# A change to a kernel

A Trainium2 kernel in raw Bass. Each change is traced through the code before it is run; then its result is given, and at the end why.

## The inputs

From the reference program:

~~~python
kernel_name = 'mk_conv_seq_d2_conv_nhwc768_r4_cd877f'
~~~

The reference program's inputs, by name, type and shape:

~~~text
x: float32 [8, 16, 16, 192]
L0_conv_qkv_w: float32 [192, 576]
L0_conv_qkv_b: float32 [576]
L0_conv_proj_w: float32 [192, 192]
L0_conv_proj_b: float32 [192]
L0_conv_rel_pos_h: float32 [27, 16]
L0_conv_rel_pos_w: float32 [27, 16]
L0_conv_norm1_w: float32 [192]
L0_conv_norm1_b: float32 [192]
L0_conv_norm2_w: float32 [192]
L0_conv_norm2_b: float32 [192]
L0_conv_fc1_w: float32 [192, 768]
L0_conv_fc1_b: float32 [768]
L0_conv_fc2_w: float32 [768, 192]
L0_conv_fc2_b: float32 [192]
L1_conv_wq: float32 [192, 576]
L1_conv_bq: float32 [576]
L1_conv_wk: float32 [192, 576]
L1_conv_bk: float32 [576]
L1_conv_wv: float32 [192, 576]
L1_conv_bv: float32 [576]
L1_conv_rel_pos_0: float32 [31, 48]
L1_conv_rel_pos_1: float32 [31, 48]
L1_conv_wo: float32 [576, 192]
L1_conv_bo: float32 [192]
L1_conv_ln1_scale: float32 [192]
L1_conv_ln1_offset: float32 [192]
L1_conv_ln2_scale: float32 [192]
L1_conv_ln2_offset: float32 [192]
L1_conv_w1: float32 [192, 768]
L1_conv_b1: float32 [768]
L1_conv_w2: float32 [768, 192]
L1_conv_b2: float32 [192]
~~~

## The kernel

This version passes the check below. Parts that the changes do not touch are left out, as marked.

~~~python
from contextlib import ExitStack
import numpy as np
import concourse.bass as bass
from concourse import mybir
F32 = mybir.dt.float32
F32R = mybir.dt.float32r
ALU = mybir.AluOpType
ACT = mybir.ActivationFunctionType
AX = mybir.AxisListType
P = 128
B, H, W, C = 8, 16, 16, 192
T = H * W
NT = T // P
CH = C // 2
MLP = 4 * C
NM = MLP // P
EPS = 1e-5
HEADS = 12
WS = 14
D0 = C // HEADS
D1 = 48
GH0 = CH // D0
NPAIR = HEADS // 2
N0 = WS * WS
HT0 = N0 // 2
NREM = T - N0
# ... lines 27 to 29 left out
K0ROWS = D0 + 2 * WS
# ... lines 31 to 36 left out
class Img:
# ... lines 38 to 47 left out
    def parity(self):
# ... lines 49 to 71 left out
def build(nc, a, out):
    with ExitStack() as ctx:
# ... lines 74 to 82 left out
        bank = [ctx.enter_context(nc.psum_tensor(f"bank{i}", [P, 512], F32)) for i in range(8)]
        S_BANK, PT_BANK, O_BANK, G_BANK = bank[0:3], bank[3:5], bank[5], bank[6:8]
        Y_BANK = O_BANK
        x_all = sb("x_all", [P, B * NT, C])
# ... lines 87 to 89 left out
        early_sizes = {"KP0": NPAIR * N0, "QR0_0": NPAIR * RPAD, "QR0_1": NPAIR * RPAD, "KR0_0": NPAIR * NREM,
                       "KR0_1": NPAIR * NREM, "V0_0": 2 * HEADS * 32, "V0_1": 2 * HEADS * 32,
                       "VR0_0": HEADS * 32, "VR0_1": HEADS * 32,
                       "relw_h0": WS * GH0 * WS, "relw_w0": WS * GH0 * WS}
        early = lent("early", [P, sum(early_sizes.values())])
        late_shapes = {"fc1_0": (CH, 2, MLP), "fc1_1": (CH, 2, MLP),
                       "wq1": (CH, 2, HEADS * D1), "wk1": (CH, 2, HEADS * D1), "wv1": (CH, 2, HEADS * D1)}
# ... lines 97 to 99 left out
        def carve(rows, name, *shape):
            at = sum(list(early_sizes.values())[:list(early_sizes).index(name)])
            view = early[0:rows, at:at + early_sizes[name]]
            letters = "abc"[:len(shape)]
            return view.rearrange(f"p ({' '.join(letters)}) -> p {' '.join(letters)}", **dict(zip(letters, shape)))
        wqkv0 = sb("wqkv0", [CH, 2, 3 * C])
        wproj0 = sb("wproj0", [P, 3, C])
        fc1w, fc1_low = zip(*(whole_and_low(f"fc1w{l}", [CH, 2, MLP]) for l in range(2)))
        fc2w = [sb(f"fc2w{l}", [P, NM, C]) for l in range(2)]
        wq1, wq1_low = whole_and_low("wq1", [CH, 2, HEADS * D1])
        wk1, wk1_low = whole_and_low("wk1", [CH, 2, HEADS * D1])
        wv1, wv1_low = whole_and_low("wv1", [CH, 2, HEADS * D1])
        wo1 = sb("wo1", [P, NPAIR, C])
# ... lines 113 to 116 left out
        kpad0 = sb("kpad0", [HALF + D0, NPAIR])
# ... lines 118 to 122 left out
        obias = [sb(f"obias{l}", [P, C]) for l in range(2)]
        fc2b = [sb(f"fc2b{l}", [P, C]) for l in range(2)]
# ... lines 125 to 130 left out
        relw = [carve(CH, "relw_h0", WS, GH0, WS), carve(CH, "relw_w0", WS, GH0, WS)] + relw1
# ... lines 132 to 142 left out
        xhat = sb("xhat", [P, NT, C])
# ... lines 144 to 146 left out
        xbias = sb("xbias", [P, NT, C])
        QK = [sb(f"QK_{i}", [P, 2 * HEADS, T]) for i in range(2)]
        Q1 = [qk[0:K1ROWS, 0:HEADS, :] for qk in QK]
        K1 = [qk[0:K1ROWS, HEADS:2 * HEADS, :] for qk in QK]
        Q0 = [qk[:, 0:NPAIR, :] for qk in QK]
        K0 = [qk[:, NPAIR:HEADS, :] for qk in QK]
        dense = sb("dense", [CH, 2 * NPAIR, T])
        rel_dense = sb("rel_dense", [P, 3, T])
        QR0 = [carve(P, f"QR0_{i}", NPAIR, RPAD) for i in range(2)]
        KR0 = [carve(P, f"KR0_{i}", NPAIR, NREM) for i in range(2)]
        KP0 = carve(P, "KP0", NPAIR, N0)
        k_const, q_const = sb("k_const", [HALF, T]), sb("q_const", [HALF, T])
# ... lines 159 to 172 stand in the diff
            relnat.append(area[0:n, (16 + i) * P:(16 + i) * P + rep * d].rearrange("r (h d) -> r h d", d=d))
        nmax = sb("nmax", [P, 3, 2])
        esum = sb("esum", [P, 3, 2])
        rsum = sb("rsum", [P, 3, 2])
        Pb = [sb(f"Pb{i}", [P, 2, T]) for i in range(3)]
        ld_x0 = sem("ld_x0")
        ld_x = sem("ld_x")
        ld_norm = sem("ld_norm")
        ld_first = sem("ld_first")
        ld_w = sem("ld_w")
        ld_later = sem("ld_later")
# ... lines 184 to 189 left out
        zeroed_v = sem("zeroed_v")
# ... lines 191 to 219 left out
        first += [(qb0[:], col(qkvb, 2)), (kb0[:], col(qkvb, 2, C))]
        first += [(kpad0[HALF * j:HALF * j + D0, :], qkvb[C:2 * C].rearrange("(i j d) -> j d i", j=2, d=D0)[j])
# ... lines 222 to 239 left out
        for j in range(4):
            late.append((wproj0[32 * j:32 * j + D0, :, :],
                         a["L0_conv_proj_w"].rearrange("(q j d) n -> j d q n", j=4, d=D0)[j]))
            late.append((vb0[32 * j:32 * j + D0, :], qkvb[2 * C:].rearrange("(q j d) -> j d q", j=4, d=D0)[j]))
# ... lines 244 to 247 left out
        def per_head(v, heads=HEADS):
            return v.unsqueeze(1).broadcast_to([v.shape[0], heads, v.shape[1]])
        def at_remainder(tile, table, first):
            e, v = EDGE * WS, tile[K0ROWS:KR0ROWS, :].rearrange("p (r c) -> p r c", c=W)
            for lo, hi, r, c in ((0, e, slice(0, WS), slice(WS, W)), (e, 2 * e, slice(WS, H), slice(0, WS)),
                                 (2 * e, NREM, slice(WS, H), slice(WS, W))):
                yield (v[:, r, c], table[first:first + 3, lo:hi].rearrange("p (r c) -> p r c", c=c.stop - c.start))
        first_rows = [(KP0[at + D0:at + KR0ROWS], per_head(a["c_hotpad"], NPAIR)) for at in (0, HALF)]
        operand_rows = [(k_const[D0:K0ROWS, :], a["c_hot0"]), *at_remainder(k_const, a["c_hotrem"], 2 * WS),
# ... lines 257 to 292 left out
        class Mlp:
            def __init__(self, l, func, x_sem, done, last):
# ... lines 295 to 305 left out
                self.hbank = [S_BANK[0], S_BANK[1], PT_BANK[0], PT_BANK[1]]
            def act_weights(self, eng):
                whole, high, _ = fc1s[self.l]
                for half in (slice(0, MLP // 2), slice(MLP // 2, MLP)):
                    nc.scalar.copy(high[:, :, half], whole[:, :, half]).then_inc(self.whi, 1)
# ... lines 311 to 316 left out
            def pe_norm(self, eng, n):
                for c in range(2):
                    if n.counts(2, 0):
                        eng.wait_ge(self.xn[c], n.at(2, 0))
                    for t in range(NT):
                        eng.wait_ge(self.norm.xhat, n.at(NT, t + 1))
                        mm = nc.tensor.transpose(G_BANK[c][0:CH, t * P:(t + 1) * P],
                                                 xhat[:, t, c * CH:(c + 1) * CH], ident[:])
                    mm.then_inc(self.xt[c], 1)
            def act_norm(self, eng, n):
# ... lines 327 to 329 left out
                for dst in (xnT, xnH):
                    nc.scalar.activation(dst[:, 0, :], G_BANK[0][0:CH, 0:T], ACT.Identity,
                                         scale=lnw[2 * self.l + 1][:, 0:1], bias=lnb[2 * self.l + 1][:, 0:1])\
                      .then_inc(self.xn[0], 1)
            def dve_norm(self, eng, n):
# ... lines 335 to 337 left out
                for dst in (xnT, xnH):
                    nc.vector.tensor_scalar(dst[:, 1, :], G_BANK[1][0:CH, 0:T], lnw[2 * self.l + 1][:, 1:2],
# ... lines 340 to 343 left out
            def pe_up(self, eng, n):
                eng.wait_ge(self.xl, n.at(1, 1))
                for m in range(NM):
# ... lines 347 to 350 left out
                    for c in range(2):
                        for i, (w, x) in enumerate(three(fc1s[self.l], xns)):
                            mm = nc.tensor.matmul(self.hbank[(n.parity * NM + m) % 4][:, 0:T],
# ... lines 354 to 356 left out
            def act_up(self, eng, n):
                for m in range(NM):
# ... lines 359 to 361 left out
                    nc.scalar.activation(hT[n.parity][:, m, :], self.hbank[(n.parity * NM + m) % 4][:, 0:T],
                                         self.func, bias=fc1b[self.l][:, m:m + 1]).then_inc(self.g, 1)
            def pe_down(self, eng, n):
                ybank = (O_BANK, S_BANK[2])[n.parity]
# ... lines 366 to 368 left out
                for t in range(NT):
                    for m in range(NM):
                        mm = nc.tensor.matmul(ybank[:, t * C:(t + 1) * C], hT[n.parity][:, m, t * P:(t + 1) * P],
                                              fc2w[self.l][:, m, :], start=(m == 0), stop=(m == NM - 1))
                mm.then_inc(self.y, 1)
            def pool_back(self, eng, n):
# ... lines 375 to 378 left out
                nc.gpsimd.tensor_tensor(xbias[:], x_all[:, bass.ds(n.at(NT, 0), NT), :],
                                        fc2b[self.l][:].unsqueeze(1).broadcast_to([P, NT, C]),
                                        ALU.add).then_inc(self.xb, 1)
            def dve_down(self, eng, n):
                ybank = (O_BANK, S_BANK[2])[n.parity]
                eng.wait_ge(self.y, n.at(1, 1))
                eng.wait_ge(self.xb, n.at(1, 1))
                nc.vector.tensor_tensor(x_all[:, bass.ds(n.at(NT, 0), NT), :],
                                        ybank[:, 0:NT * C].rearrange("p (t c) -> p t c", t=NT), xbias[:],
# ... lines 388 to 467 left out
        class Attention:
            def __init__(self, l, x_before, done, units, pv_after):
                self.l, self.done, self.units = l, done, units
                self.norm = Norm(2 * l, x_before)
                self.NU = len(units)
                self.pv_after = pv_after
                tiles = [len(self.tiles(u)) for u in range(self.NU)]
                self.cum = [sum(tiles[:u]) for u in range(self.NU + 1)]
                self.NTL = self.cum[-1]
                self.pt_cum = [[sum(self.pt_engine(v) == e for v in range(u)) for u in range(self.NU + 1)]
                               for e in range(2)]
                s = f"a{l}_"
                self.s_rdy = sem(s + "scores")
# ... lines 481 to 492 left out
            def pe_scores(self, eng, n, u):
                used = self.cum[u - 2] if u >= 2 else self.cum[self.NU + u - 2] - self.NTL
                if n.counts(self.NTL, used):
                    eng.wait_ge(self.e_rdy, n.at(self.NTL, used))
                self.emit_scores(eng, n, u).then_inc(self.s_rdy, 1)
# ... lines 498 to 500 left out
            def dve_max(self, eng, n, u):
                eng.wait_ge(self.s_rdy, n.at(self.NU, u + 1))
# ... lines 503 to 505 left out
            def act_exp(self, eng, n, u):
                eng.wait_ge(self.m_rdy, n.at(self.NU, u + 1))
                if n.counts(self.NU, u - 2):
                    eng.wait_ge(self.t_rdy, n.at(self.NU, u - 2))
# ... lines 510 to 515 left out
            def dve_norm(self, eng, n, u):
                rows, _, keep = self.tiles(u)[0]
                k = len(self.tiles(u))
                eng.wait_ge(self.e_rdy, n.at(self.NTL, self.cum[u + 1]))
                nc.vector.reciprocal(rsum[0:rows, u % 3, 0:k], esum[0:rows, u % 3, 0:k]).then_inc(self.r_rdy, 1)
                eng.wait_ge(self.r_rdy, n.at(self.NU, u + 1))
# ... lines 522 to 524 left out
            def pe_probsT(self, eng, n, u):
                eng.wait_ge(self.p_rdy, n.at(self.NTL, self.cum[u + 1]))
                m, v = (n, u - 2) if u >= 2 else (n.prev(), self.NU + u - 2)
# ... lines 528 to 533 left out
            def pt_out(self, eng, n, u, copy):
                eng.wait_ge(self.t_rdy, n.at(self.NU, u + 1))
# ... lines 536 to 538 left out
                copy(*self.pt_views(u)).then_inc(self.pt[self.pt_engine(u)], 1)
# ... lines 540 to 542 left out
            def pe_transpose_x(self, eng, n):
                for c in range(2):
                    self.g_free(eng, n, c, 0)
                    for t in range(NT):
                        eng.wait_ge(self.norm.xhat, n.at(NT, t + 1))
                        mm = nc.tensor.transpose(G_BANK[c][0:CH, t * P:(t + 1) * P],
                                                 xhat[:, t, c * CH:(c + 1) * CH], ident[:])
                    mm.then_inc(self.g_rdy[c], 1)
            def act_xn(self, eng, n):
# ... lines 552 to 555 left out
                nc.scalar.activation(xnT[:, 0, :], G_BANK[0][0:CH, 0:T], ACT.Identity,
                                     scale=lnw[2 * self.l][:, 0:1], bias=lnb[2 * self.l][:, 0:1]).then_inc(self.g_out[0], 1)
            def dve_xn(self, eng, n):
# ... lines 559 to 562 left out
                nc.vector.tensor_scalar(xnT[:, 1, :], G_BANK[1][0:CH, 0:T], lnw[2 * self.l][:, 1:2],
# ... lines 564 to 571 left out
            def pool_xbias(self, eng, n):
# ... lines 573 to 578 left out
                nc.gpsimd.tensor_tensor(xbias[:], x_all[:, bass.ds(n.at(NT, 0), NT), :],
                                        obias[self.l][:].unsqueeze(1).broadcast_to([P, NT, C]),
                                        ALU.add).then_inc(self.xb, 1)
            def dve_back(self, eng, n):
                eng.wait_ge(self.y, n.at(1, 1))
                eng.wait_ge(self.xb, n.at(1, 1))
                nc.vector.tensor_tensor(x_all[:, bass.ds(n.at(NT, 0), NT), :],
                                        Y_BANK[:, 0:NT * C].rearrange("p (t c) -> p t c", t=NT), xbias[:],
                                        ALU.add).then_inc(self.done, 1)
            def run(self, eng, which, meanwhile=None, between={}, started=False, before_v=None, following=None):
                fronts = {"pe": self.pe_fronts, "act": self.act_fronts, "dve": self.dve_fronts}[which]
                slot = {"pe": self.pe_slot, "act": self.act_slot, "dve": self.dve_slot}[which]
                for k in sorted(fronts):
                    if started and k <= 2:
                        continue
                    if before_v and k == self.V_SLOT:
                        before_v(eng)
                    for f in fronts[k]:
                        f(eng, Img(0, 0))
                    if k in between:
                        between[k](eng)
# ... lines 600 to 606 stand in the diff
                        self.act_exp(eng, Img(0, 0), u)
                else:
                    for u in range(3):
                        self.dve_max(eng, Img(0, 0), u)
                    self.dve_norm(eng, Img(0, 0), 0)
                def step(n, has_prev, has_next):
                    def ahead(u, k):
                        if u + k < self.NU:
                            return n, u + k
                        return (n.next(), u + k - self.NU) if has_next else None
                    for u in range(self.NU):
                        slot(eng, n, u, has_prev, ahead)
# ... lines 619 to 637 left out
            def groups_at(self, n, u, has_prev):
                behind = u - self.VALUES_BEHIND
                if behind < 0:
                    return [(n.prev(), g) for g in self.pv_after.get(self.NU + behind, ())] if has_prev else []
                return [(n, g) for g in self.pv_after.get(behind, ())]
            def pe_slot(self, eng, n, u, has_prev, ahead):
                if ahead(u, 3):
                    self.pe_scores(eng, *ahead(u, 3))
                self.pe_probsT(eng, n, u)
                if u == 2 and ahead(self.NU - 1, 1):
# ... lines 648 to 652 left out
            def act_slot(self, eng, n, u, has_prev, ahead):
                if ahead(u, 2):
                    self.act_exp(eng, *ahead(u, 2))
                if self.pt_engine(u) == 0:
                    self.pt_out(eng, n, u, nc.scalar.copy)
                if u == 2 and ahead(self.NU - 1, 1):
# ... lines 659 to 661 left out
            def dve_slot(self, eng, n, u, has_prev, ahead):
                if ahead(u, 1):
                    self.dve_norm(eng, *ahead(u, 1))
                if self.pt_engine(u) == 1:
                    self.pt_out(eng, n, u, nc.vector.tensor_copy)
                if ahead(u, 3):
                    self.dve_max(eng, *ahead(u, 3))
                for m, g in self.groups_at(n, u, has_prev):
                    self.dve_ao(eng, m, g)
                if u == 1 and ahead(self.NU - 1, 1):
# ... lines 672 to 674 left out
            def run_pool(self, eng, following, started=False, before_front=None, after_front=None):
# ... lines 676 to 679 left out
                    self.norm.pool_rstd(eng, Img(0, 0))
                if before_front:
                    before_front(eng)
                self.pool_front(eng, Img(0, 0))
                if after_front:
                    after_front(eng)
                def step(n, has_prev, has_next):
                    if has_next:
                        front(n.next())
                    else:
                        following(eng)
# ... lines 691 to 696 stand in the diff
            VALUES_BEHIND = 1
            def pt_engine(self, u):
                return int(self.units[u][0] == "rem" or u % 6 == 3)
            def tiles(self, u):
                return [(P, N0, N0)] * 2 if self.units[u][0] == "main" else [(P, NREM + N0, NREM)]
            def emit_scores(self, eng, n, u):
                h = self.units[u][1]
                p = n.parity
                eng.wait_ge(self.gath, n.at(6, 6))
                land(eng, "pe")
                for keys, lo, hi in ((KR0[p], 0, NREM), (KP0, NREM, NREM + N0)):
                    for j in range(2):
                        rows = slice(HALF * j, HALF * (j + 1))
                        mm = nc.tensor.matmul(S_BANK[u % 3][rows, lo:hi], QR0[p][rows, h, :], keys[rows, h, :],
# ... lines 711 to 722 stand in the diff
                    eng.wait_ge(self.scat[i], n.at(16 * 2, 16 * 2))
                    eng.wait_ge(self.relscat[i], n.at(16 * 4, 16 * 4))
                for t in range(2):
                    for j in range(2):
                        rows = slice(HALF * j, HALF * (j + 1))
                        k = K0[p][rows, i, :].rearrange("k (r c) -> k r c", c=W)[:, 0:WS, 0:WS]
                        mm = nc.tensor.matmul(S_BANK[(u + j) % 3][:, t * N0:(t + 1) * N0],
# ... lines 730 to 741 stand in the diff
                    self.pe_values(eng, m, g)
                if u == self.VALUES_BEHIND and has_prev:
                    self.pe_back(eng, n.prev())
            def emit_probsT(self, eng, n, u):
                kind, h = self.units[u]
                pb, ptb = Pb[u % 3], PT_BANK[u % 2]
                if kind == "main":
                    for kc in range(2):
                        for t in range(2):
                            mm = nc.tensor.transpose(ptb[0:HT0, kc * T + t * P:kc * T + (t + 1) * P],
                                                     pb[:, t, kc * HT0:(kc + 1) * HT0], ident[:])
                    return mm
                return nc.tensor.transpose(ptb[0:NREM, 0:P], pb[:, 0, 0:NREM], ident[:])
            def pt_views(self, u):
                kind, h = self.units[u]
# ... lines 757 to 763 stand in the diff
                p = n.parity
                for e in range(2):
                    eng.wait_ge(self.pt[e], n.at(self.pt_cum[e][-1], self.pt_cum[e][6 * q + 6]))
                if q == 0 and n.counts(1, 0):
                    eng.wait_ge(self.done, n.at(1, 0))
                if n.counts(9, 3 * q):
                    eng.wait_ge(self.ao[0], n.at(9, 3 * q))
                if n.counts(3, q):
                    eng.wait_ge(self.ao[1], n.at(3, q))
                for kc in range(2):
                    for j in range(4):
                        nc.tensor.matmul(O_BANK[32 * j:32 * j + 32, 0:N0], V0[p][:, kc, 4 * q + j, :],
                                         PTm0[:, 4 * q + j, kc, :], start=(kc == 0), stop=(kc == 1))
                for j in range(4):
                    mm = nc.tensor.matmul(O_BANK[32 * j:32 * j + 32, N0:T], VR0[p][:, 4 * q + j, :],
                                          PTr0[:, 2 * q + j // 2, RPAD * (j % 2):RPAD * (j % 2) + NREM],
# ... lines 780 to 783 left out
            def act_ao(self, eng, n, q):
# ... lines 785 to 789 left out
                parts = ((ao[:, 0:WS, WS:W], N0, e), (ao[:, WS:H, 0:WS], N0 + e, e),
                         (ao[:, WS:H, WS:W], N0 + 2 * e, EDGE * EDGE))
                for dst, at, k in parts:
                    nc.scalar.copy(dst, O_BANK[:, at:at + k].rearrange("p (r c) -> p r c", c=dst.shape[2]))\
                      .then_inc(self.ao[0], 1)
            def dve_ao(self, eng, n, q):
# ... lines 796 to 799 left out
                nc.vector.tensor_copy(self.ao_view(q)[:, 0:WS, 0:WS],
                                      O_BANK[:, 0:N0].rearrange("p (r c) -> p r c", c=WS)).then_inc(self.ao[1], 1)
            def pe_back(self, eng, n):
# ... lines 803 to 806 left out
                for t in range(NT):
                    for q in range(3):
                        mm = nc.tensor.matmul(Y_BANK[:, t * C:(t + 1) * C], AO0[:, q, t * P:(t + 1) * P],
                                              wproj0[:, q, :], start=(q == 0), stop=(q == 2))
                mm.then_inc(self.y, 1)
            def xn_views(self, c):
                return (xm0[:, c, :].rearrange("p (r c) -> p r c", c=WS),
                        G_BANK[c][0:CH, 0:T].rearrange("p (r c) -> p r c", c=W)[:, 0:WS, 0:WS])
            def act_xn(self, eng, n):
# ... lines 816 to 821 left out
                super().act_xn(eng, n)
            def dve_xn(self, eng, n):
# ... lines 824 to 829 left out
                super().dve_xn(eng, n)
            def pe_qk(self, eng, n, g):
                self.xn_ready(eng, n)
                for b in range(2):
                    self.g_free(eng, n, b, 1 + g)
                    for c in range(2):
                        mm = nc.tensor.matmul(G_BANK[b][0:CH, 0:T], wqkv0[:, c, b * C + g * CH:b * C + (g + 1) * CH],
                                              xnT[:, c, :], start=(c == 0), stop=(c == 1))
                    mm.then_inc(self.g_rdy[b], 1)
            def act_q(self, eng, n, g):
# ... lines 840 to 846 left out
                nc.scalar.activation(self.qd[:, g, :], G_BANK[0][0:CH, 0:T], ACT.Identity,
                                     bias=qb0[:, g:g + 1]).then_inc(self.g_out[0], 1)
            def dve_k(self, eng, n, g):
# ... lines 850 to 854 left out
                nc.vector.tensor_scalar(self.kd[:, g, :], G_BANK[1][0:CH, 0:T], kb0[:, g:g + 1], D0 ** -0.5,
                                        ALU.add, ALU.mult).then_inc(self.g_out[1], 1)
            def pe_v(self, eng, n):
                for t in range(2):
                    self.g_free(eng, n, t, 4)
                    for c in range(2):
                        eng.wait_ge(self.xmain[c], n.at(1, 1))
                        mm = nc.tensor.matmul(G_BANK[t][0:HT0, 0:C], xm0[:, c, t * HT0:(t + 1) * HT0],
                                              wqkv0[:, c, 2 * C:3 * C], start=(c == 0), stop=(c == 1))
                    mm.then_inc(self.g_rdy[t], 1)
                self.g_free(eng, n, 0, 5)
                eng.wait_ge(self.xgath, n.at(3, 3))
                for c in range(2):
                    mm = nc.tensor.matmul(G_BANK[0][0:NREM, 0:C], xr0[:, c, :], wqkv0[:, c, 2 * C:3 * C],
                                          start=(c == 0), stop=(c == 1))
                mm.then_inc(self.g_rdy[0], 1)
            def act_v(self, eng, n):
                eng.wait_ge(self.g_rdy[0], n.at(6, 5))
                if n.counts(3, -3):
                    eng.wait_ge(self.pv, n.at(3, -3))
# ... lines 875 to 881 stand in the diff
                if n.counts(3, -3):
                    eng.wait_ge(self.pv, n.at(3, -3))
                nc.vector.tensor_copy(V0[n.parity][:, 1, :, 0:D0],
                                      G_BANK[1][0:HT0, 0:C].rearrange("p (h d) -> p h d", d=D0))\
                  .then_inc(self.g_out[1], 1)
            def pe_rel(self, eng, n, b):
                eng.wait_ge(self.g_out[0], n.at(6, 3))
                if isinstance(n.pair, int) and n.pair == 0:
                    eng.wait_ge(relw_h0_done, WS)
                    eng.wait_ge(relw_w0_done, WS)
                self.g_free(eng, n, b, 3)
                lines = G_BANK[b][0:GH0 * WS, :].rearrange("p (i x) -> p i x", i=H)
# ... lines 894 to 898 left out
            def dve_rel(self, eng, n):
# ... lines 900 to 904 left out
                nc.vector.tensor_copy(self.reld[0].rearrange("p g (r c) -> p g r c", c=W),
                                      G_BANK[1][0:m, :].rearrange("p (r g c) -> p g r c", g=2, c=W)).then_inc(self.g_out[1], 1)
            def act_rel(self, eng, n):
# ... lines 908 to 912 left out
                nc.scalar.copy(self.reld[1].rearrange("p g (r c) -> p g r c", c=W),
                               G_BANK[0][0:m, :].rearrange("p (c g r) -> p g r c", g=2, r=H)).then_inc(self.g_out[0], 1)
            def scatter_rel(self, eng, p, heads):
                for h in heads:
                    for i in range(2):
                        at = HALF * (h % 2) + D0 + i * WS
                        eng.dma_start(Q0[p][at:at + WS, h // 2:NPAIR:3, :],
                                      self.reld[i][h * WS:(h + 1) * WS, :, :]).then_inc(self.relscat[h // 2], 16)
            def sp(self, eng, after_first):
                def image(n):
                    p = n.parity
# ... lines 924 to 927 left out
                    if n.counts(self.NU, -self.NU):
                        eng.wait_ge(self.s_rdy, n.at(self.NU, -self.NU))
# ... lines 930 to 933 left out
                    for h in range(GH0):
                        at = HALF * (h % 2)
                        eng.dma_start(QK[p][at:at + D0, h // 2:2 * NPAIR:3, :],
                                      dense[h * D0:(h + 1) * D0, 0:4, :]).then_inc(self.scat[h // 2], 16)
# ... lines 938 to 948 left out
            def pool_front(self, eng, n):
                p, e = n.parity, EDGE * WS
# ... lines 951 to 954 left out
                cuts = ((0, e, slice(0, WS), slice(WS, W)), (e, 2 * e, slice(WS, H), slice(0, WS)),
                        (2 * e, NREM, slice(WS, H), slice(WS, W)))
# ... lines 957 to 964 left out
                if n.counts(self.NU, -self.NU):
                    eng.wait_ge(self.s_rdy, n.at(self.NU, -self.NU))
# ... lines 967 to 972 left out
            def setup(self):
                self.qd, self.kd = dense[:, 0:2, :], dense[:, 2:4, :]
                self.reld = [dense[0:GH0 * WS, 4 + 2 * i:6 + 2 * i, :] for i in range(2)]
                self.scat = [sem(f"a0_scatter{i}") for i in range(3)]
                self.relscat = [sem(f"a0_relscat{i}") for i in range(3)]
                self.gath = sem("a0_gather")
                self.xmain = [sem("a0_xm0"), sem("a0_xm1")]
                self.xgath = sem("a0_xgather")
                self.pe_fronts = {2: [self.pe_transpose_x], 3: each(self.pe_qk, (0,)), 4: each(self.pe_qk, (1,)),
                                  6: each(self.pe_rel, (1,)), 7: each(self.pe_rel, (0,)), 10: [self.pe_v]}
                self.act_fronts = {2: [self.act_xn], 3: each(self.act_q, (0,)), 4: each(self.act_q, (1,)),
                                   7: [self.act_rel], 10: [self.act_v]}
# ... lines 985 to 990 stand in the diff
            VALUES_BEHIND = 1
            def pt_engine(self, u):
                return u % 4 == 3
            def tiles(self, u):
                return [(P, T, T)] * 2
            def emit_scores(self, eng, n, u):
                p = n.parity
                if u == 0:
                    eng.wait_ge(self.scat, n.at(64, 64))
                    eng.wait_ge(self.relscat, n.at(64, 64))
                    eng.wait_ge(self.relscat_w, n.at(64, 64))
                for t in range(NT):
                    mm = nc.tensor.matmul(S_BANK[u % 3][:, t * T:(t + 1) * T], Q1[p][:, u, t * P:(t + 1) * P],
                                          K1[p][:, u, :], start=True, stop=True)
                return mm
            def emit_probsT(self, eng, n, u):
                for kc in range(2):
                    for t in range(NT):
                        mm = nc.tensor.transpose(PT_BANK[u % 2][:, kc * T + t * P:kc * T + (t + 1) * P],
                                                 Pb[u % 3][:, t, kc * P:(kc + 1) * P], ident[:])
                return mm
            def pt_views(self, u):
                return PT1[:, u % 4, :, :].rearrange("p k q -> p (k q)"), PT_BANK[u % 2][:, 0:2 * T]
            def pt_free(self, u):
                return NPAIR, u // 2 - 1
            def pe_values(self, eng, n, q):
                p = n.parity
# ... lines 1018 to 1028 left out
            def act_ao(self, eng, n, q):
# ... lines 1030 to 1032 left out
                nc.scalar.copy(AO1[:, q, :], O_BANK[:, 0:T]).then_inc(self.ao[0], 1)
            def dve_ao(self, eng, n, q):
                pass
            def pe_back(self, eng, n):
# ... lines 1037 to 1039 left out
                for t in range(NT):
                    for q in range(NPAIR):
                        mm = nc.tensor.matmul(Y_BANK[:, t * C:(t + 1) * C], AO1[:, q, t * P:(t + 1) * P],
                                              wo1[:, q, :], start=(q == 0), stop=(q == NPAIR - 1))
                mm.then_inc(self.y, 1)
            def act_xn(self, eng, n):
# ... lines 1046 to 1049 left out
                for dst, done in ((xnT, self.x_whole[0]), (xnH, self.g_out[0])):
                    nc.scalar.activation(dst[:, 0, :], G_BANK[0][0:CH, 0:T], ACT.Identity,
                                         scale=lnw[2][:, 0:1], bias=lnb[2][:, 0:1]).then_inc(done, 1)
            def dve_xn(self, eng, n):
# ... lines 1054 to 1057 left out
                for dst, done in ((xnT, self.x_whole[1]), (xnH, self.g_out[1])):
                    nc.vector.tensor_scalar(dst[:, 1, :], G_BANK[1][0:CH, 0:T], lnw[2][:, 1:2], lnb[2][:, 1:2],
# ... lines 1060 to 1064 left out
            def pe_qk(self, eng, n, g):
                eng.wait_ge(self.xl, n.at(1, 1))
                for b, w_parts in enumerate((wq1s, wk1s)):
                    self.g_free(eng, n, b, 1 + g)
                    for c in range(2):
                        for i, (w, x) in enumerate(three(w_parts, xns)):
                            mm = nc.tensor.matmul(G_BANK[b][0:CH, 0:T], w[:, c, g * CH:(g + 1) * CH], x[:, c, :],
                                                  start=(c == 0 and i == 0), stop=(c == 1 and i == 2))
                    mm.then_inc(self.g_rdy[b], 1)
            def act_q(self, eng, n, g):
# ... lines 1075 to 1080 left out
                nc.scalar.activation(self.qd[:, g, :], G_BANK[0][0:CH, 0:T], ACT.Identity,
                                     bias=qb1[:, g:g + 1]).then_inc(self.g_out[0], 1)
            def dve_k(self, eng, n, g):
# ... lines 1084 to 1087 left out
                nc.vector.tensor_scalar(self.kd[:, g, :], G_BANK[1][0:CH, 0:T], kb1[:, g:g + 1], D1 ** -0.5,
                                        ALU.add, ALU.mult).then_inc(self.g_out[1], 1)
            def pe_v(self, eng, n, t):
                half = HEADS * D1 // 2
                for b in range(2):
                    self.g_free(eng, n, b, 9 + t)
                    for c in range(2):
                        for i, (x, w) in enumerate(three(xns, wv1s)):
                            mm = nc.tensor.matmul(G_BANK[b][:, 0:half], x[:, c, t * P:(t + 1) * P],
# ... lines 1097 to 1099 left out
            def v_views(self, n, t, b):
                return (V1[n.parity][:, t, b * NPAIR:(b + 1) * NPAIR, 0:D1],
                        G_BANK[b][:, 0:HEADS * D1 // 2].rearrange("p (h d) -> p h d", d=D1))
            def act_v(self, eng, n, t):
# ... lines 1104 to 1106 left out
                nc.scalar.copy(*self.v_views(n, t, 0)).then_inc(self.g_out[0], 1)
# ... lines 1108 to 1112 left out
            def pe_rel(self, eng, n):
                eng.wait_ge(self.g_out[0], n.at(11, 7))
                for b in range(2):
                    self.g_free(eng, n, b, 7)
                    for i in range(8):
                        for s in range(4):
# ... lines 1119 to 1121 left out
                            mm = nc.tensor.matmul(G_BANK[b][32 * s:32 * s + 32, 48 * i:48 * i + 48],
# ... lines 1123 to 1125 left out
            def rel_views(self, b, s):
                rows = slice(64 * s, 64 * s + 64)
                src = G_BANK[b][rows, 0:8 * 48]
# ... lines 1129 to 1132 left out
            def act_rel(self, eng, n):
# ... lines 1134 to 1137 left out
                for s in range(2):
                    nc.scalar.copy(*self.rel_views(0, s)).then_inc(self.g_out[0], 1)
# ... lines 1140 to 1146 left out
            def sp(self, eng):
                def image(n):
                    p = n.parity
                    if n.counts(self.NU, -self.NU):
                        eng.wait_ge(self.s_rdy, n.at(self.NU, -self.NU))
# ... lines 1152 to 1154 left out
                    for j in range(2):
                        eng.dma_start(Q1[p][0:D1, j:HEADS:2, :], self.qd[D1 * j:D1 * (j + 1), :, :]).then_inc(self.scat, 16)
                    eng.wait_ge(self.g_out[1], n.at(11, 7))
                    land(eng, "sp")
                    for j in range(2):
                        eng.dma_start(K1[p][0:D1, j:HEADS:2, :], self.kd[D1 * j:D1 * (j + 1), :, :]).then_inc(self.scat, 16)
# ... lines 1161 to 1169 left out
            def scatter_rel(self, eng, n, halves):
                for s in halves:
                    for j in range(2):
                        at = K1REL + H * (s // 2)
                        first = 6 * (s % 2) + j
                        eng.dma_start(Q1[n.parity][at:at + H, first:first + 5:2, :],
                                      self.reld[32 * s + H * j:32 * s + H * (j + 1), :, :])\
                           .then_inc((self.relscat, self.relscat_w)[s // 2], 16)
            def pool_front(self, eng, n):
                if n.counts(self.NU, -self.NU):
                    eng.wait_ge(self.s_rdy, n.at(self.NU, -self.NU))
# ... lines 1181 to 1215 left out
        a1 = Attention1(1, lambda n: (xdone[1], n.at(1, 1)), xdone[2], [("main", h) for h in range(HEADS)],
# ... lines 1217 to 1219 left out
        a1.setup()
        stages = (a0, m0, a1, m1)
        def stage_start(eng, i):
            if i:
                eng.wait_ge(xdone[i - 1], B)
        ctx.enter_context(nc.allow_non_contiguous_dma(reason="bias vectors to columns, a few KB once"))
        block = ctx.enter_context(nc.Block())
        zero_weights = [vb0, wproj0, vb1, wo1]
        zero_pad = [KP0] + [QR0[i][:, :, NREM:RPAD] for i in range(2)]
        def constant_rows(eng, copy, src, dst, done, count):
            for half in range(2):
# ... lines 1231 to 1237 stand in the diff
        relw_spec = ((WS, GH0, blk0), (WS, GH0, blk0), (H, 2, blk1), (W, 2, blk1))
        def spread(engine, i):
            win, heads, blk = relw_spec[i]
            for line in range(win):
                row = reltab[i][:, win - 1 - line:2 * win - 1 - line]
                yield engine.tensor_tensor(relw[i][:, line, :, :], row.unsqueeze(1).broadcast_to([CH, heads, win]),
                                           blk[:].unsqueeze(2).broadcast_to([CH, heads, win]), ALU.mult)
        def table_products(layer):
            for i in (2 * layer, 2 * layer + 1):
                n = reltab[i].shape[1]
                nc.tensor.matmul(tab_bank[0:CH, 32 * i:32 * i + n], relnat[i].rearrange("r h d -> r (h d)"),
                                 (flip, flip27)[layer == 0][:], start=True, stop=True).then_inc(prep_pe, 1)
        def pe_meanwhile(pe):
# ... lines 1251 to 1254 left out
            for l, (w, k) in enumerate(((wproj0, 3), (wo1, NPAIR))):
                for q in range(k):
                    mm = nc.tensor.matmul(O_BANK[:, l * C:(l + 1) * C], vbc[l][:, q, :], w[:, q, :],
# ... lines 1258 to 1263 left out
        def dve_meanwhile(dve):
# ... lines 1265 to 1270 left out
            for at in (0, HALF):
                nc.vector.tensor_scalar(KP0[at:at + D0], kpad0[at:at + D0].unsqueeze(2).broadcast_to([D0, NPAIR, N0]),
                                        D0 ** -0.5, None, ALU.mult).then_inc(kpad_done, 1)
            dve.wait_ge(prep_pe, 6)
            dve.wait_ge(ld_w, 16 * len(rest))
            for l in range(2):
                nc.vector.tensor_tensor(obias[l][:], O_BANK[:, l * C:(l + 1) * C], obias[l][:], ALU.add)\
# ... lines 1278 to 1281 left out
        def act_weights1(act, n):
            if weights_at(n) is not None:
                whole, high, _ = attention1_weights[weights_at(n)]
                nc.scalar.copy(high, whole).then_inc(w1_high, 1)
# ... lines 1286 to 1320 left out
        @block.gpsimd
        def _(pool):
            nc.gpsimd.memset(mhalf[:], -0.5).then_inc(prep_pool, 1)
            for z in zero_weights:
                nc.gpsimd.memset(z[:], 0.0).then_inc(zeroed, 1)
            for z in zero_pad:
                nc.gpsimd.memset(z, 0.0).then_inc(zeroed_pad, 1)
            pool.wait_ge(prep_pool, 1)
            def tables(pool):
                pool.wait_ge(zeroed_pad, 3)
                for dst, src in first_rows:
                    pool.dma_start(dst, src).then_inc(ld_const, 16)
# ... lines 1333 to 1339 stand in the diff
                pool.wait_ge(prep_dve, 2)
                for instruction in spread(nc.gpsimd, 1):
                    instruction.then_inc(relw_w0_done, 1)
                pool.wait_ge(ld_const, 16 * len(first_rows))
            a0.run_pool(pool, following=lambda e: m0.norm.pool_rstd(e, Img(0, 0)), before_front=tables)
            stage_start(pool, 1)
            pool.wait_ge(ld_later, 16 * len(later))
            m0.run_pool(pool, pool_weights1, lambda e: a1.norm.pool_rstd(e, Img(0, 0)))
            stage_start(pool, 2)
            for v in V1:
                nc.gpsimd.memset(v[:, :, :, D1:64], 0.0).then_inc(prep_pool, 1)
            a1.run_pool(pool, following=lambda e: m1.norm.pool_rstd(e, Img(0, 0)), started=True,
# ... lines 1352 to 1374 left out
        def _(act):
            act.wait_ge(zeroed_const, 2)
            for dst, src in operand_rows:
                act.dma_start(dst, src).then_inc(ld_rows0, 16)
            for dst, src in rest:
                act.dma_start(dst, src).then_inc(ld_w, 16)
            act.wait_ge(ld_rows0, 16 * len(operand_rows))
            constant_rows(act, nc.scalar.copy, q_const, Q0[0], zeroed_even, 0)
            act.wait_ge(ld_norm, 16 * len(for_norm))
            def loaded(act):
                act.wait_ge(ld_first, 16 * len(first))
            def scatter_first(act):
# ... lines 1387 to 1393 stand in the diff
            a0.run(act, "act", between={2: loaded, 7: scatter_first}, following=start_mlp0)
            stage_start(act, 1)
            m0.run(act, "act", act_weights1, following=lambda e, part: a1.start(e, "act", m0, part))
            a1.run(act, "act", m1.act_weights, started=True, following=lambda e, part: m1.start(e, "act", a1, part))
            stage_start(act, 3)
            m1.run(act, "act")
        @block.vector
        def _(dve):
            for z in (k_const, q_const):
                nc.vector.memset(z[:], 0.0).then_inc(zeroed_const, 1)
            dve.wait_ge(ld_norm, 16 * len(for_norm))
            def tables(dve):
                dve.wait_ge(ld_first, 16 * len(first))
                dve.wait_ge(prep_pe, 2)
                for i in (0, 1):
                    nc.vector.tensor_copy(reltab[i][:], tab_bank[0:CH, 32 * i:32 * i + 27]).then_inc(prep_dve, 1)
                dve.wait_ge(prep_dve, 2)
                for instruction in spread(nc.vector, 0):
                    instruction.then_inc(relw_h0_done, 1)
            def constant_keys(dve):
# ... lines 1414 to 1420 stand in the diff
            a0.run(dve, "dve", dve_meanwhile, {0: constant_keys, 2: tables, 6: zeros_there},
                   following=start_mlp0)
            stage_start(dve, 1)
            m0.run(dve, "dve", dve_tables1, following=lambda e, part: a1.start(e, "dve", m0, part))
            a1.run(dve, "dve", started=True, following=lambda e, part: m1.start(e, "dve", a1, part))
            stage_start(dve, 3)
            m1.run(dve, "dve")
def shape_constants():
    c = {"c_ident": np.eye(P), "c_flip31": np.eye(31)[::-1], "c_flip27": np.eye(27)[::-1]}
    ch = np.arange(CH)
    c["c_blk0"] = ch[:, None] // D0 == np.arange(GH0)
# ... lines 1432 to 1441 left out
    c["c_qwin"] = np.concatenate([np.arange(3)[:, None] == window, np.zeros((3, RPAD - NREM))], axis=1)
    kh, kw = np.arange(N0) // WS, np.arange(N0) % WS
# ... lines 1444 to 1447 left out
def kernel(**inputs):
# ... lines 1449 to 1456 left out
    out = nc.dram_tensor("out", (B, H, W, C), F32, kind="ExternalOutput").ap()
# ... lines 1458 to 1460 left out
~~~

## The check

Each version is built for the chip and then run in the instruction-level simulator with its race detector on. The run must end, and the outputs must be finite and agree with the reference within bounds. A version can fail by a data race, a semaphore race, a deadlock, NaN or inf, wrong values, a read of memory that it has not written, or a refusal by the build. The simulator fills memory that was never written with NaN and refuses most reads of bytes that still belong to an earlier tile. The race detector takes semaphore waits and drains, with what follows from them, as order. Queue order serves between TensorE's matmuls and transposes, except in the row-tile case below; on another engine it does not order a compute instruction's write after an earlier compute instruction's read, whatever the distance. It also counts as data races, when nothing orders them, two engines on one PSUM bank and 32-partition quadrant, reads included; two matmuls from different row tiles of one tiling mode into one bank and quadrant; and two Pool instructions in which different Q7 cores both read or both write the same 16 partitions, the cores being counted from each operand's start partition. A wait on an engine's compute instruction covers its earlier compute instructions. Most reads of SBUF or PSUM bytes last written under another tensor's name are refused, padding included.

## Change 1, to the kernel above

~~~diff
--- before.py
+++ after.py
@@ -159,14 +159,14 @@
         xr0 = sb("xr0", [CH, 2, NREM])
         xm0 = rel_dense[0:CH].rearrange("p g t -> p (g t)")[:, 0:2 * N0].rearrange("p (c t) -> p c t", c=2)
         V0 = [carve(HT0, f"V0_{i}", 2, HEADS, 32) for i in range(2)]
-        VR0 = [carve(NREM, f"VR0_{i}", HEADS, 32) for i in range(2)]
+        VR0 = [carve(P, f"VR0_{i}", HEADS, 32) for i in range(2)]
         area = sb("area", [P, 2 * NT * HEADS * 64 + (8 + NPAIR) * T])
         PTm0 = area[0:HT0, 0:HEADS * 2 * N0].rearrange("p (h k q) -> p h k q", h=HEADS, k=2)
         hT = [area[:, i * NM * T:(i + 1) * NM * T].rearrange("p (m t) -> p m t", m=NM) for i in range(2)]
         V1 = [area[:, i * 1536:(i + 1) * 1536].rearrange("p (t h d) -> p t h d", t=NT, h=HEADS) for i in range(2)]
         PT1 = area[:, 3072:3072 + 8 * T].rearrange("p (b k q) -> p b k q", b=4, k=2)
         AO1 = area[:, 3072 + 8 * T:3072 + (8 + NPAIR) * T].rearrange("p (q t) -> p q t", q=NPAIR)
-        PTr0 = area[0:NREM, HEADS * 2 * N0:HEADS * 2 * N0 + NPAIR * P].rearrange("p (h q) -> p h q", h=NPAIR)
+        PTr0 = area[:, HEADS * 2 * N0:HEADS * 2 * N0 + NPAIR * P].rearrange("p (h q) -> p h q", h=NPAIR)
         AO0 = area[:, HEADS * 2 * N0 + NPAIR * P:HEADS * 2 * N0 + NPAIR * P + 3 * T].rearrange("p (q t) -> p q t", q=3)
         relnat = []
         for i, (n, rep, d) in enumerate(((27, GH0, D0), (27, GH0, D0), (31, 2, D1), (31, 2, D1))):
@@ -600,7 +600,7 @@
                 if meanwhile:
                     meanwhile(eng)
                 if which == "pe":
-                    for u in range(3):
+                    for u in range(self.FIRST_SCORES):
                         self.pe_scores(eng, Img(0, 0), u)
                 elif which == "act":
                     for u in range(2):
@@ -691,6 +691,7 @@
                     self.pool_xbias(eng, n)
                 image_loop(eng, step)
         class Attention0(Attention):
+            FIRST_SCORES = 1
             G_USES = (6, 5)
             G_OUTS = (6, 5)
             V_SLOT = 10
@@ -711,12 +712,8 @@
                                               start=True, stop=True)
                 return mm
             def pe_scores(self, eng, n, u):
-                if u % 3 == 2:
-                    super().pe_scores(eng, n, u)
-                if u % 3:
-                    return
                 p, i = n.parity, u // 3
-                used = self.cum[u - 1] if u else -self.NTL + self.cum[self.NU - 1]
+                used = self.cum[u]
                 if n.counts(self.NTL, used):
                     eng.wait_ge(self.e_rdy, n.at(self.NTL, used))
                 if i < 3:
@@ -730,12 +727,11 @@
                                               Q0[p][rows, i, t * P:(t + 1) * P], k, start=True, stop=True)
                         if t == 1:
                             mm.then_inc(self.s_rdy, 1)
+                self.emit_scores(eng, n, u + 2).then_inc(self.s_rdy, 1)
             def pe_slot(self, eng, n, u, has_prev, ahead):
-                if u % 3 == 2 and ahead(u, 3):
-                    self.pe_scores(eng, *ahead(u, 3))
+                if u % 3 == 2 and ahead(u, 1):
+                    self.pe_scores(eng, *ahead(u, 1))
                 self.pe_probsT(eng, n, u)
-                if u % 3 == 0 and ahead(u, 3):
-                    self.pe_scores(eng, *ahead(u, 3))
                 if u == 2 and ahead(self.NU - 1, 1):
                     self.pe_transpose_x(eng, n.next())
                 for m, g in self.groups_at(n, u, has_prev):
@@ -757,7 +753,7 @@
                 if kind == "main":
                     return (PTm0[:, h, :, :].rearrange("p k (r c) -> p k r c", c=WS),
                             PT_BANK[u % 2][0:HT0, :].rearrange("p (k r c) -> p k r c", k=2, c=W)[:, :, 0:WS, 0:WS])
-                return PTr0[:, h, :], PT_BANK[u % 2][0:NREM, 0:P]
+                return PTr0[0:NREM, h, :], PT_BANK[u % 2][0:NREM, 0:P]
             def pt_free(self, u):
                 return 3, u // 6 - 2
             def pe_values(self, eng, n, q):
@@ -875,7 +871,7 @@
                 nc.scalar.copy(V0[n.parity][:, 0, :, 0:D0], G_BANK[0][0:HT0, 0:C].rearrange("p (h d) -> p h d", d=D0))\
                   .then_inc(self.g_out[0], 1)
                 eng.wait_ge(self.g_rdy[0], n.at(6, 6))
-                nc.scalar.copy(VR0[n.parity][:, :, 0:D0], G_BANK[0][0:NREM, 0:C].rearrange("p (h d) -> p h d", d=D0))\
+                nc.scalar.copy(VR0[n.parity][0:NREM, :, 0:D0], G_BANK[0][0:NREM, 0:C].rearrange("p (h d) -> p h d", d=D0))\
                   .then_inc(self.g_out[0], 1)
             def dve_v(self, eng, n):
                 eng.wait_ge(self.g_rdy[1], n.at(5, 5))
@@ -985,6 +981,7 @@
                 self.dve_fronts = {0: [self.dve_stats], 1: [self.dve_xhat], 2: [self.dve_xn], 3: each(self.dve_k, (0,)),
                                    4: each(self.dve_k, (1,)), 6: [self.dve_rel], 10: [self.dve_v]}
         class Attention1(Attention):
+            FIRST_SCORES = 3
             G_USES = (10, 10)
             G_OUTS = (11, 11)
             V_SLOT = 7
@@ -1231,7 +1228,7 @@
                 copy(dst[HALF * half:HALF * (half + 1)], src[:].unsqueeze(1).broadcast_to([HALF, NPAIR, T]))                    .then_inc(done, 1)
                 if count:
                     eng.wait_ge(done, count + half)
-        zero_v = VR0 + V0
+        zero_v = VR0 + V0 + [PTr0]
         vbc = [area[:, 0:3 * P].rearrange("p (q m) -> p q m", q=3),
                area[:, 3 * P:(3 + NPAIR) * P].rearrange("p (q m) -> p q m", q=NPAIR)]
         tab_bank = O_BANK
@@ -1333,7 +1330,7 @@
                 pool.wait_ge(a0.norm.xhat, NT)
                 for z in zero_v:
                     nc.gpsimd.memset(z[:], 0.0).then_inc(zeroed_v, 1)
-                pool.wait_ge(zeroed_v, 4)
+                pool.wait_ge(zeroed_v, 5)
                 pool.wait_ge(ld_rows0, 16 * len(operand_rows))
                 constant_rows(pool, nc.gpsimd.tensor_copy, k_const, K0[1], zeroed_odd, 1)
                 constant_rows(pool, nc.gpsimd.tensor_copy, q_const, Q0[1], zeroed_odd, 3)
@@ -1387,7 +1384,7 @@
                 act.wait_ge(a0.g_out[0], 4)
                 act.wait_ge(a0.g_out[1], 4)
                 a0.scatter_rel(act, 0, range(GH0 // 2, GH0))
-                act.wait_ge(zeroed_v, 4)
+                act.wait_ge(zeroed_v, 5)
             def start_mlp0(act, part):
                 act.wait_ge(ld_later, 16 * len(later))
                 m0.start(act, "act", a0, part)
@@ -1414,7 +1411,7 @@
                 dve.wait_ge(ld_rows0, 16 * len(operand_rows))
                 constant_rows(dve, nc.vector.tensor_copy, k_const, K0[0], zeroed_even, 0)
             def zeros_there(dve):
-                dve.wait_ge(zeroed_v, 4)
+                dve.wait_ge(zeroed_v, 5)
             def start_mlp0(dve, part):
                 dve.wait_ge(ld_later, 16 * len(later))
                 m0.start(dve, "dve", a0, part)
~~~

### Trace

1. The diff, in order.
 - VR0 is carved with P rows in place of NREM. PTr0 becomes all 128 rows of `area`, columns 4704 to 5472.
 - The prologue of `run` issues `FIRST_SCORES` calls of `pe_scores`: 1 in Attention0, 3 in Attention1.
 - `Attention0.pe_scores` loses the `u % 3` split, uses `cum[u]`, and appends the remainder unit u+2.
 - `pe_slot` issues scores at u%3==2 with `ahead(u, 1)`, where mains were issued at u%3==0 with `ahead(u, 3)` and remainders at u%3==2 with `ahead(u, 3)`.
 - `pt_views` and `act_v` slice to NREM rows.
 - `zero_v` gains PTr0, and three waits on `zeroed_v` go from 4 to 5.

2. Constants. N0=196 and NREM=60. The printed `u % 3`, `u + 2` and `i = u // 3` fit units in triples: two mains and one remainder. With 6 pairs, NU=18. Each triple has 2+2+1=5 tiles, so NTL=30.

3. Do the wider operands read unwritten rows? `VR0[p][:, 4 * q + j, :]` and PTr0 now contract over 128 rows. Pool memsets all of VR0 and PTr0 (`zero_v = VR0 + V0 + [PTr0]`, five tiles, five increments of `zeroed_v`). ACT writes only rows 0 to 59 of VR0 after its wait for 5. DVE writes PTr0 rows 0 to 59 after `zeros_there`. Rows 60 to 127 stay zero, so the extra products are 0. PE reads after waits on `pt`, whose remainder increments come from DVE after its wait. This closes.

4. Does the PTr0 memset hit other tenants of `area`? `vbc` ends at column 9*128=1152. `relnat` ends at 19*128+96=2528. PTr0 starts at 12*2*196=4704, and AO0 starts at 5472. No overlap at that time. VR0 keeps its columns in `early`, which already has P rows. Both are SBUF memsets, legal on Pool. No space is added.

5. Are the S banks free when new scores are written? For u=3, `used = cum[3]` is 5, so the exps of units 0, 1 and 2 are complete, and each `act_exp` follows `m_rdy`, so the maxima are done. Banks 0, 1 and 2 are all free. For u=0 of image 1 the wait is 30*1+0, every tile of image 0. The main row tiles j=0 and j=1 write banks 0 and 1; the remainder's row tiles write partitions 0-63 and 64-127 of bank 2, different quadrants. No bank conflict is visible.

6. Do the `s_rdy` counts agree? One call gives two mains and one remainder, three increments. Six calls per image give 18. The prologue gives 3, and slots 2, 5, 8, 11, 14 give 15 more; slot 17 gives the next image's first 3. Counts agree.

7. Consumers of `s_rdy` keep their places. `dve_slot` still does `self.dve_max(eng, *ahead(u, 3))`. First trips, image 0:
 - DVE slot 0: norm(1), then max(3), which waits for `s_rdy` 4.
 - PE slot 0: probsT(0). PE slot 1: probsT(1), whose norm(1) precedes max(3) on DVE. PE slot 2: scores(3,4,5), waiting for exp(2), which ACT issues in its slot 0.
 So PE reaches slot 2 and max(3) proceeds. Units 3 to 5 likewise proceed as far as the softmax chain alone goes.

8. What else does PE wait on between slot 0 and slot 2 once a previous image exists? `pe_slot` does `if u == self.VALUES_BEHIND and has_prev: self.pe_back(eng, n.prev())`, with VALUES_BEHIND=1: in slot 1, ahead of the scores of slot 2. `pe_back` reads all three groups of AO0, q=0 to 2. Part of each group is written by `dve_ao` (rows 0 to 13, columns 0 to 13), so a wait for `ao[1]` is needed; its lines 803 to 806 are left out.

9. Where does DVE issue `dve_ao(prev, 2)`? `groups_at` for u=0 gives `pv_after.get(self.NU + behind, ())` with behind=-1, which is key 17. The table is not printed. `pe_values` for q=2 waits for `pt_cum[e][18]`, all 18 units, and unit 17 is the last, so key 17 is what the has_prev branch and `pe_back` at slot 1 both fit. In `dve_slot` the line `self.dve_max(eng, *ahead(u, 3))` stands before the `dve_ao` loop.

10. Image 1 by hand, with that key:
 - PE slot 17 of image 0 issues scores 0, 1, 2 of image 1, so `s_rdy` reaches 18+3=21.
 - PE slot 0: probsT(0), values(image 0, q=2). PE slot 1: probsT(1), then `pe_back(image 0)`, needing the third `ao[1]` increment.
 - DVE slot 0: norm(1), pt_out if its own, then max(3) waiting for `s_rdy` 18+4=22. The third `ao[1]` increment is behind it in the same queue.
 - Increment 22 comes from scores(3) at PE slot 2, behind `pe_back`.
 PE waits for DVE and DVE for PE. Formerly scores(3) was issued at PE slot 0, before slot 1, which kept this open.

11. Is there a second such loop in the fronts? `pe_fronts` puts `pe_qk` 0 at 3 and `pe_qk` 1 at 4; `dve_fronts` puts `dve_k` 0 at 3. DVE slot 3 has max(6), waiting for PE slot 5. If the front runs after the slot on DVE, `g_free` of `pe_qk` 1 at PE slot 4 waits for `dve_k` 0 behind max(6). The ordering inside `step` (lines 619 to 637) is left out, so this is only possible.

12. Could the first loop be absent? Only if group 2 hung on key 16, so that it ran in slot 17, where DVE's max(next, 2) is already served. The printed lines point to 17. The Trainium skill's big picture page says engines have separate instruction streams and synchronize only through semaphores, so neither engine can pass its waiting instruction.

13. Weighing: zeros, banks and counts hold. The cycle of steps 8 to 10 is independent of timing and is met at the first image with a predecessor. The forecast is a hang, with some doubt over the unprinted `pv_after`.

Verdict before the run: it deadlocks (chance of passing: 17 in 100).

### Result

The version deadlocked.

~~~text
DeadlockException: Deadlock detected!
simulate(): machine quiescent with 14 timeline(s) still parked — deadlock:
  Core 0: DVE waits for PE, PE waits for DVE.
  Core 0: DVE is stuck at I-9931 (TensorReduce, kernel.py:504): a0_scores (Sem139) is 6 and must be >= 7. PE I-1225 (Matmult, kernel.py:726) would add 1, but comes 5 instructions after I-1218, where PE is stuck; 137 more instructions would add to it.
  Core 0: PE is stuck at I-1218 (Matmult, kernel.py:832): a0_g1out (Sem155) is 6 and must be >= 7. DVE I-9936 (TensorScalarPtr, kernel.py:851) would add 1, but comes 3 instructions after I-9931, where DVE is stuck; 33 more instructions would add to it.
  Core 0: SP is stuck at I-123 (EventSemaphore, just after kernel.py:1308): a0_g0out (Sem154) is 8 and must be >= 9. ACT I-7520 (Activation, kernel.py:843) would add 1, but comes 4 instructions after I-7514, where ACT is stuck; 39 more instructions would add to it.
  Core 0: ACT is stuck at I-7514 (EventSemaphore, just before kernel.py:513): a0_max (Sem140) is 6 and must be >= 7. DVE I-9931 (TensorReduce, kernel.py:504) would add 1, but DVE is stuck at it; 137 more instructions would add to it.
  Core 0: PL is stuck at I-577 (EventSemaphore, just before kernel.py:956): a0_scatter0 (Sem207) is 32 and must be >= 64. SP I-128 (DMACopy, kernel.py:932) would add 16, but comes 4 instructions after I-123, wh
~~~

## Trying a fix

Step 11: DVE waits in `max(6)` for `a0_scores` 7, with `dve_k` 0 behind it. PE waits in `pe_qk` 1 for `a0_g1out` 7, with that score behind it. A repair must issue whole triples at `u % 3 == 0`, which also opens step 10's loop.

~~~diff
--- before.py
+++ after.py
@@ -730,7 +730,7 @@
                 self.emit_scores(eng, n, u + 2).then_inc(self.s_rdy, 1)
             def pe_slot(self, eng, n, u, has_prev, ahead):
-                if u % 3 == 2 and ahead(u, 1):
-                    self.pe_scores(eng, *ahead(u, 1))
                 self.pe_probsT(eng, n, u)
+                if u % 3 == 0 and ahead(u, 3):
+                    self.pe_scores(eng, *ahead(u, 3))
                 if u == 2 and ahead(self.NU - 1, 1):
                     self.pe_transpose_x(eng, n.next())
~~~

Slots 0, 3, 6, 9 and 12 give 15 increments of `s_rdy` and slot 15 the next image's 3. The wait for `cum[u]` needs the exp of unit u-1, which opens ACT's same slot and whose maximum DVE issued one slot earlier. Scores now precede `pe_qk`, `pe_v` and `pe_back`. The new risk is `gath` for the next image at slot 15 instead of 17, with its Pool lines partly left out. A pass is expected. Chance of passing: 84 in 100.

The patched version passed the check.

The pass confirms that the patch cures the cycle while each call still issues a whole triple; no chip run was made. It gives up the issue slot `u % 3 == 2`. The cause's "must issue whole triples at `u % 3 == 0`" is too strong: slot `u % 3 == 1` with `ahead(u, 2)`, before `pe_probsT`, also looks possible, untested. Whether step 10's loop was there to be opened rests on the unprinted `pv_after` and `pe_back` waits.

## Why change 1 failed

The rule comes from the code's waits and the big picture page of the Trainium skill: each engine has its own instruction stream and synchronizes through semaphores, so a wait cannot be passed by what stands behind it. Before the change the mains of unit 6 went out in PE slot 3, ahead of `pe_qk` with g=1, so DVE's maximum could finish and `dve_k` follow. A chip would hang too.

The trace in hindsight. The forecast was right. It was reached mainly by another cause: step 10 chose an image-1 cycle through `pe_back`, which the run never got to.

Step 11 described the reported cycle, but left it "only possible". The printed `slot(eng, n, u, has_prev, ahead)` as first statement of the trip already favoured it, and the message settles it.

Step 13 puts the hang too late with "met at the first image with a predecessor": it is met in image 0, at DVE slot 3.

Steps 8, 9, 10 and 12 rested on the left-out `pe_back` waits and `pv_after` table, and no run tested their cycle. The patched version does not have it, since scores(3) is issued at PE slot 0, before `pe_back`. Step 7's progress of units 3 to 5 fits the value 6.

To carry over. When an instruction that another engine waits for is issued later in its own engine's queue, check everything between the old and new place, in the first image too: does the issuing engine wait there, directly or through a third engine, for work that the consumer queues behind its own wait for that instruction?
